# A change to a kernel

A Trainium2 kernel in raw Bass. Each change is traced through the code before it is run; then its result is given, and at the end why.

## The inputs

From the reference program:

~~~python
kernel_name = 'mk_gnn_resnorm_d2_gnn_r8_118ed0'
~~~

The reference program's inputs, by name, type and shape:

~~~text
x: float32 [6250, 256]
src: int32 [106250]
dst: int32 [106250]
edge_weight: float32 [106250]
edge_weight_n2: float32 [106250]
L0_gnn_gamma: float32 [256]
L0_gnn_beta: float32 [256]
L0_gnn_W_in: float32 [256, 256]
L0_gnn_b_in: float32 [256]
L0_gnn_W_out: float32 [256, 256]
L0_gnn_b_out: float32 [256]
L0_gnn_W_x2i: float32 [512, 512]
L0_gnn_b_x2i: float32 [512]
L0_gnn_W_h2h: float32 [256, 512]
L1_gnn_weight: float32 [256, 256]
L1_gnn_bias: float32 [256]
~~~

## The kernel

This version passes the check below. Parts that the changes do not touch are left out, as marked.

~~~python
import concourse.bass as bass
import concourse.mybir as mybir
from contextlib import ExitStack
P = 128
N, D, E = 6250, 256, 106250
NT = -(-N // P)
NTP = NT + 1
FULL = N // P
TAIL = N - FULL * P
CPG = 4
GE = CPG * P
NG = -(-(E // GE + NT) // 8) * 8
NG_PLAIN = -(-(-(-E // GE)) // 8) * 8
NC = NG * CPG
NM = NG_PLAIN * CPG
NX = NC - NM
UR = 256
NU = E // UR + NT
RW = 4
SUMS = 258
MW = 260
# ... lines 22 to 24 left out
FIRST = 23
GATES = 3
RING = 4
# ... lines 28 to 45 left out
def need(engine, semaphore, value):
    if not isinstance(value, int) or value > 0:
        engine.wait_ge(semaphore, value)
def is_tile(t):
    return not isinstance(t, int) or 0 <= t < NT
def over_tiles(engine, step, after=0, lag=1, turn=2):
    peeled = -(-lag // turn)
    for t in range(turn * peeled):
        step(t, t % turn)
    with engine.Fori(peeled, FULL // turn) as i:
        for s in range(turn):
            step(turn * i + s, s)
    for t in range(FULL, FULL + 1 + after):
        step(t, t % turn)
def gnn_program(nc, x, src, dst, edge_weight, edge_weight_n2, gamma, beta, w_in, b_in, w_out, b_out,
                w_x2i, b_x2i, w_h2h, w_l1, b_l1, out):
    ctx = ExitStack()
    with ctx:
# ... lines 64 to 71 left out
        S = Semaphores()
# ... lines 73 to 79 left out
        node_a = sb("node_a", [P, NTP, D])
        node_c = sb("node_c", [P, NTP, MW])
        X_AT = RING * CPG * MW + 2 * NC
        work = sb("work", [P, X_AT + 4160])
        def area(at, shape, dt=F32):
            n = 1
            for d in shape:
                n *= d
            v = work[:, at:at + n]
            if len(shape) == 2:
                v = v.rearrange("p (a b) -> p a b", b=shape[1])
            elif len(shape) == 3:
                v = v.rearrange("p (a b c) -> p a b c", b=shape[1], c=shape[2])
            return v if dt == F32 else v.bitcast(dt)
# ... lines 94 to 96 left out
        win, mask, scan, rank, half_win, half_unit, upper_half, win_b = (part_c(k) for k in range(8))
        mask_i, scan_i = mask.bitcast(I32), scan.bitcast(I32)
        win_m, scan_m, rank_m, half_win_m, upper_m = (v[:, 0:NM] for v in (win, scan, rank, half_win, upper_half))
        mask_im, scan_im = mask_i[:, 0:NM], scan_i[:, 0:NM]
        kept, rest_cnt = sb("kept", [P, NX]), sb("rest_cnt", [P, NTP // 2])
# ... lines 102 to 117 left out
        w1 = sb("w1", [P, 2, D])
# ... lines 119 to 122 left out
        eps_c = sb("eps_c", [P, 1])
        dev = sb("dev", [P, 2])
        ident, ones, upper = sb("ident", [P, P]), sb("ones", [P, P]), sb("upper", [P, P])
        iota = sb("iota", [P, P])
        iota_w = sb("iota_w", [P, NTP])
# ... lines 128 to 131 left out
        cnt, ends, starts = sb("cnt", [P, NTP]), sb("ends", [P, NTP]), sb("starts", [P, NTP])
        alig, aligi = sb("alig", [P, NTP]), sb("aligi", [P, NTP], I32)
# ... lines 134 to 150 left out
        zeros = sb("zeros", [P, 1, MW])
        stage = sb("stage", [P, RING, CPG], I32)
        bn6, mv, rstd = sb("bn6", [P, 2, 6]), sb("mv", [P, 4, 2]), sb("rstd", [P, 4, 1])
        mv_all, rstd_all = kept[:, 0:2 * NT].rearrange("p (t k) -> p t k", k=2), kept[:, 2 * NT:3 * NT]
        big = area(0, [RING, CPG, MW])
        hot_at = RING * CPG * MW
        hot = area(hot_at, [2, CPG, P])
        hot_b = [area(hot_at + 1024 + k * GE, [CPG, P]) for k in range(2)] + [v.rearrange("p (a b) -> p a b", b=P) for v in (bio_b, bx_b)]
        hot_w = area(hot_at + 1024, [2, CPG, P])
# ... lines 160 to 162 left out
        cx, cg, ct = (area(extra + a, [n]) for a, n in ((0, D), (D, 3 * D), (4 * D, D)))
        pair = area(hot_at + 2048, [RING, 4, MW])
        gates_in = columns[:, 8 * D:8 * D + GATES * 4 * D].rearrange("p (k n) -> p k n", k=GATES)
# ... lines 166 to 172 stand in the diff
        last_hot = [hot[:, k, :, :] for k in range(2)] + [area(hot_at + 2304 + k * GE, [CPG, P]) for k in range(LAST_HOTS - 2)]
        last_rows = [big[:, k, :, 0:D] for k in range(RING)] + [area(hot_at + 2304 + (LAST_HOTS - 2) * GE, [CPG, D])] + [
# ... lines 175 to 179 left out
        in_sums = node_a[:, :, :].rearrange("p t d -> p (t d)").rearrange("p (k n) -> p k n", k=2)
# ... lines 181 to 186 stand in the diff
        def halves(v):
            return v.rearrange("p (k n) -> p k n", k=2)
        def bank(name, n=1):
            return ctx.enter_context(nc.psum_tensor(name, [P, n * 2 * D], F32))
        banks23, banks67 = bank("ps23", 2), bank("ps67", 2)
# ... lines 192 to 197 stand in the diff
            return v.rearrange("(o n) -> o n", o=1)
        edges = ((src, raw_si, "ends_loaded"), (dst, raw_di, "ends_loaded"),
                 (edge_weight, raw[2], "weight_loaded"), (edge_weight_n2, raw[3], "weight_loaded"))
        PLAIN, ALL = NG_PLAIN // RING, NG // RING
        PAIRS = NU // 2
        PAIRS_T = PAIRS // (PLAIN - FIRST)
        PACKED = NTP // 2
# ... lines 205 to 212 left out
        SQUARED = SUMMED + 1 + FULL // 4
        SHIFTS = SQUARED + 5
# ... lines 215 to 220 stand in the diff
            sp.wait_ge(S["pads_set"], 1)
# ... lines 222 to 239 left out
            sp.wait_ge(S["lows"], 1)
# ... lines 241 to 251 left out
            sp.dma_start(xt[0:TAIL, :], x[FULL * P:N, :]).then_inc(S["xt_loaded"], 16)
# ... lines 253 to 275 left out
            def out_turn(i):
                for s in range(RING):
                    out_loads(RING * i + s, s)
                    if s == 2 and is_tile(i):
                        sp.wait_ge(S["c_h"], i + 1)
                        sp.wait_ge(S["c_turned"], i + 1)
                        if isinstance(i, int) and i + 1 == FULL:
                            sp.dma_start(cx[0:TAIL, :], x[FULL * P:N, :]).then_inc(S["cx_loaded"], 16)
                        elif is_tile(i + 1):
                            sp.dma_start(cx, x[bass.ds((i + 1) * P, P), :]).then_inc(S["cx_loaded"], 16)
                    if s == 3 and is_tile(i):
                        sp.wait_ge(S["c_sum"], i + 1)
                        sp.dma_start(gate_rows[bass.ds(i * P, P), :], cg).then_inc(S["c_stored"], 16)
# ... lines 289 to 299 left out
            with sp.If(general):
                for k in range(RING):
                    sp.wait_ge(S[f"sent{k}"], 16 * CPG * ALL)
# ... lines 303 to 313 left out
            def gates_load(t, s):
# ... lines 315 to 317 left out
                if isinstance(t, int) and t == FULL:
                    sp.dma_start(gates_in[0:TAIL, s, 3 * D:4 * D], x[FULL * P:N, :]).then_inc(S[f"gates_load{s}"], 16)
# ... lines 320 to 323 left out
            sp.dma_start(const_b.rearrange("p k n -> p (k n)"),
                         const_rows.rearrange("(o k) n -> o (k n)", o=1).broadcast_to([P, 4 * D])).then_inc(S["const_moved"], 16)
            def x1_store(k, n=SPAN):
                sp.wait_ge(S["x1_made"], k * SPAN + n)
                sp.dma_start(x1_table[bass.ds(k * (SPAN * P), n * P), :].rearrange("(t p) d -> p t d", p=P),
                             node_c[:, bass.ds(k * SPAN, n), 0:D]).then_inc(S["x1_stored"], 16)
# ... lines 330 to 338 left out
                x1_store(k)
# ... lines 340 to 356 stand in the diff
            link = Chain(pool, S["constants"])
            nc.gpsimd.memset(ones[:, :], 1.0)
# ... lines 359 to 370 left out
            nc.gpsimd.memset(node_a[:, :, :], 0.0).then_inc(S["constants"], 1)
            pool.wait_ge(S["flagged"], 1)
            general = nc.gpsimd.value_load(flag[0:1, 0:1], min_val=0, max_val=1)
            with pool.If(general):
                pool.wait_ge(S["re_cleared"], 16 * (NG // 16))
                with pool.Fori(0, NC // RING) as i:
                    pool.wait_ge(S["re_staged"], i + 1)
                    pool.sem_inc(S["may"], 1)
# ... lines 379 to 382 left out
            def gather(table, tag, lo, hi):
                with pool.Fori(lo, hi) as i:
                    for s in range(RING):
                        pool.wait_ge(S[f"{tag}_staged"], RING * i + s + 1)
                        pool.sem_inc(S["may"], 1)
# ... lines 388 to 392 left out
            pool.sem_inc(S["may"], 1)
# ... lines 394 to 400 left out
                        pool.sem_inc(S["may"], 1)
# ... lines 402 to 406 left out
            pool.sem_inc(S["may"], 1)
# ... lines 408 to 416 left out
                pool.sem_inc(S["may"], 1)
# ... lines 418 to 425 left out
                pool.sem_inc(S["may"], 1)
                nc.gpsimd.tensor_tensor(y, y, xn[:, s % 2, :], ALU.add).then_inc(S["e_y"], 1)
            over_tiles(pool, x_and_new, turn=SPAN)
            pool.wait_ge(S["x1_ready"], 1)
            pool.sem_inc(S["may"], 1)
            pool.wait_ge(S["back_kept"], 2 * PAIRS)
            pool.sem_inc(S["may"], 1)
# ... lines 433 to 436 left out
                    pool.sem_inc(S["may"], 1)
# ... lines 438 to 442 left out
        def _(act):
# ... lines 444 to 470 left out
                act.sem_inc(S["may"], 1)
                nc.scalar.activation(xs[0:p, s, 0:n * D], xs[0:p, s, 0:n * D], ACT.Square).then_inc(S["x_sq"], 1)
            def in_scale(i, s):
                act.wait_ge(S[f"in_rows{s}"], (i + 1) * 16 * CPG)
                act.sem_inc(S["may"], 1)
                for j in range(CPG):
                    last = nc.scalar.activation(big[:, s, j, 0:D], big[:, s, j, 0:D], ACT.Copy,
                                                scale=carried[:, bass.ds((RING * i + s) * CPG + j, 1), 1])
# ... lines 479 to 484 left out
                act.sem_inc(S["may"], 1)
# ... lines 486 to 521 left out
            def out_turn(i, tiles):
                for s in range(RING):
                    g = RING * i + s
                    act.wait_ge(S["out_mm"], g + 1)
                    need(act, S[f"sent{s}"], i * 16 * CPG)
                    act.sem_inc(S["may"], 1)
                    for j in range(CPG):
                        b = ps[2 * (s % 2) + j // 2]
                        last = nc.scalar.activation(big[:, s, j, 0:D], b[:, (j % 2) * D:(j % 2 + 1) * D], ACT.Copy,
                                                    scale=carried[:, bass.ds(g * CPG + j, 1), 0])
                    last.then_inc(S["out_msg"], 1)
                    if s == 0 and tiles:
                        act.wait_ge(S["c_turned"], i + 1)
                        need(act, S["c_mm"], i)
                        nc.scalar.activation(ct, ps[6][:, 0:D], ACT.Copy).then_inc(S["c_out"], 1)
# ... lines 537 to 550 left out
                act.sem_inc(S["may"], 1)
# ... lines 552 to 557 left out
            act.sem_inc(S["may"], 1)
# ... lines 559 to 573 left out
            def gates_step(t, s):
                r = 1 - s
                if is_tile(t):
                    need(act, S["e_turned"], t - 1)
                    act.sem_inc(S["may"], 1)
                    nc.scalar.activation(node_rows[:, s, :], tile_of(node_c, t), ACT.Copy).then_inc(S["e_rows"], 1)
                if is_tile(t - 1):
# ... lines 581 to 583 left out
                    nc.scalar.activation(st[:, r, 2:4, :], halves(ps[r][:, 0:D]), ACT.Copy).then_inc(S["e_out"], 1)
                if is_tile(t - 3):
# ... lines 586 to 590 left out
                    nc.scalar.activation(in_sums[:, :, bass.ds((t - 3) * P, P)], halves(zeros[:, 0, 0:D]), ACT.Copy).then_inc(S["in_cleared"], 1)
            def deviation(k, n=SPAN):
                act.wait_ge(S["y_stats"], k + 1)
                act.sem_inc(S["may"], 1)
                nc.scalar.activation(rstd_all[:, bass.ds(k * SPAN, n)], mv_all[:, bass.ds(k * SPAN, n), 1], ACT.Sqrt,
                                     bias=eps_c[:, :]).then_inc(S["y_dev"], 1)
# ... lines 597 to 608 left out
            def square_pair(k, s, p=P, n=2):
                act.wait_ge(S["x1_shifted"], k + 1)
                act.sem_inc(S["may"], 1)
# ... lines 612 to 614 left out
                    square_pair(2 * i + s, s)
# ... lines 616 to 634 stand in the diff
            pe.wait_ge(S["widest"], 1)
            nc.tensor.matmul(ps[6][:, 0:1], ones[:, :], widest[:, :], start=True, stop=True).then_inc(S["widest"], 1)
# ... lines 637 to 643 stand in the diff
            def by_chunk(v):
# ... lines 645 to 658 left out
            def turn(to, v, half, turned):
# ... lines 660 to 667 left out
            pe.wait_ge(S["lows"], 1)
# ... lines 669 to 681 left out
            def in_turn(i, after=None):
                for s in range(RING):
                    in_mm(i, s)
                    if after:
                        after(i, s)
            def x_sum(i, s):
                pe.wait_ge(S[f"xs_loaded{s}"], 16 * i)
                nc.tensor.matmul(ps[0][:, :], ones[:, :], xs[:, s, :], start=isinstance(i, int) and s == 0, stop=False).then_inc(S["x_used"], 1)
# ... lines 690 to 696 left out
            def last_square_sums(i, s):
                if s < 2:
                    x_square_sum(i, s)
                elif s == 2:
                    pe.wait_ge(S["x_sq"], XPAIRS + 1)
                    nc.tensor.matmul(ps[1][:, 0:D], ones[0:TAIL, :], xs[0:TAIL, 0, 0:D], start=False, stop=True).then_inc(S["x_sq_used"], 1)
# ... lines 703 to 707 left out
            nc.tensor.matmul(ps[0][:, 0:D], ones[0:TAIL, :], xt[0:TAIL, :], start=False, stop=True).then_inc(S["x_sum"], 1)
# ... lines 709 to 715 stand in the diff
            for i in range(X_SHIFT + 1, RANKED - 1):
                in_turn(i, x_square_sum)
# ... lines 718 to 775 left out
            def out_turn(i, tiles, first=False):
                for s in range(RING):
# ... lines 778 to 789 stand in the diff
                        for k in range(2):
                            last = nc.tensor.transpose(ps[6][:, k * P:(k + 1) * P], cx[:, k * P:(k + 1) * P], ident[:, :])
                        last.then_inc(S["c_turned"], 1)
                    if s == 1 and tiles:
                        pe.wait_ge(S["c_out"], i + 1)
                        need(pe, S["c_sum"], i)
                        for k in range(2):
                            last = nc.tensor.matmul(ps[7][:, :], ct[:, k * P:(k + 1) * P], wh[:, k, :], start=k == 0, stop=k == 1)
                        last.then_inc(S["c_mm"], 1)
# ... lines 799 to 893 left out
            for k in range(2):
                last = nc.tensor.matmul(ps[7][:, 0:D], mean_t[:, k, :], w1[:, k, :], start=k == 0, stop=k == 1)
# ... lines 896 to 909 stand in the diff
            V = nc.vector
# ... lines 911 to 937 left out
            with dve.If(general):
# ... lines 939 to 960 left out
                with dve.Fori(0, NTP) as w:
# ... lines 962 to 964 left out
                    V.tensor_copy(cnt[:, bass.ds(w, 1)], scan[:, NC - 1:NC])
                    chain(V.tensor_tensor(mask, scan, mask, ALU.mult))
# ... lines 967 to 973 stand in the diff
                sub(V.tensor_tensor(starts[:, :], ends[:, :], alig[:, :], ALU.subtract))
                sub(V.scalar_tensor_tensor(basew[:, :], starts[:, :], -1.0, ps[6][:, 0:NTP], ALU.add, ALU.add))
# ... lines 976 to 979 left out
                def hand(i):
                    need(dve, S["re_put"], i * 16 * RING)
                    dve.sem_inc(S["may"], 1)
# ... lines 983 to 1051 left out
            dve.sem_inc(S["lows"], 1)
# ... lines 1053 to 1059 left out
            link(V.tensor_copy(carried[:, :, 2], scan_i))
# ... lines 1061 to 1066 stand in the diff
                mean_of(mean_b, ps[0])
            def x_shift(i, s):
                def run():
# ... lines 1070 to 1072 left out
                    V.tensor_tensor(v, v, mean, ALU.subtract).then_inc(S["x_shifted"], 1)
                return run
            def x_shift_last():
                dve.wait_ge(S["x_sq_used"], XPAIRS - RING + 1)
                V.tensor_tensor(xs[0:TAIL, 0, 0:D], xt[0:TAIL, :], mean_b[0:TAIL, :], ALU.subtract).then_inc(S["x_shifted"], 1)
# ... lines 1078 to 1102 left out
            def scale_product(c):
                dve.wait_ge(S["prep_mm"], 3 + c)
                for k in range(2):
# ... lines 1106 to 1114 stand in the diff
                v = V.value_load(low_two[0:1, bass.ds(2 * i + s // 2, 1)], min_val=0, max_val=((N - P) << LOW_BITS) + N - P)
                return [(v & ((1 << LOW_BITS) - 1)).with_bounds(min_val=0, max_val=N - P),
                        (v >> LOW_BITS).with_bounds(min_val=0, max_val=N - P)]
            def add_in(g, s, low):
                dve.wait_ge(S["in_mm"], g + 1)
# ... lines 1120 to 1129 stand in the diff
                    if s == 0 and not first:
                        lows = two_lows(i - 1, 2)
                    elif s % 2:
                        lows = two_lows(i, s - 1)
                    if not (first and s == 0):
                        add_in(g - 1, (s - 1) % RING, lows[(s - 1) % 2])
                        if not (last and s > 0):
                            dve.sem_inc(S["may"], 1)
                            stage_in(g + RING - 1, (s - 1) % RING)
                    for step in steps[1:]:
                        step()
                    if between and s == 2:
                        between()
            def in_start(lo):
                dve.sem_inc(S["may"], 1)
                for s in range(RING):
                    stage_in(lo * RING + s, s)
            def in_end(hi):
                add_in(hi * RING - 1, RING - 1, two_lows(hi - 1, 2)[1])
# ... lines 1149 to 1165 stand in the diff
                        dve.wait_ge(S["base_chain"], w * 2 + n + 1)
                        do().then_inc(S["base_chain"], 1)
                    return run
# ... lines 1169 to 1175 left out
            dve.sem_inc(S["rank_chain"], 1)
            dve.wait_ge(S["low_tabs"], 32)
            lows = low_tab[:, :].rearrange("p (n u) -> p n u", u=2)
# ... lines 1179 to 1182 left out
            with dve.Fori(1, X_SHIFT) as i:
                in_turn(i, in_order(rank_steps(3 * i - 3) + rank_steps(3 * i - 2) + rank_steps(3 * i - 1)))
# ... lines 1185 to 1191 stand in the diff
                V.tensor_scalar(aligi[:, PACKED:NTP], aligi[:, 0:PACKED], 12, None, ALU.logical_shift_right)
                link(V.tensor_scalar(aligi[:, 0:PACKED], aligi[:, 0:PACKED], 4095, None, ALU.bitwise_and))
# ... lines 1194 to 1199 left out
            def upper_apart():
                link(V.tensor_tensor(unit, unit, rank_m, ALU.subtract))
                link(V.tensor_tensor(unit, unit, upper_m, ALU.mult))
            def ranks_joined():
# ... lines 1204 to 1210 stand in the diff
                link(V.tensor_tensor_scan(ends[:, :], alig[:, :], alig[:, :], 0.0, ALU.add, ALU.max))
                link(V.tensor_tensor(starts[:, :], ends[:, :], alig[:, :], ALU.subtract))
# ... lines 1213 to 1229 left out
            def row_tables():
# ... lines 1231 to 1236 left out
                V.tensor_scalar(pair_row[:, :], iota_u[0:1, :].rearrange("p (q u) -> p q u", u=2)[:, :, 0], starts[0:1, 0:1],
# ... lines 1238 to 1244 stand in the diff
                link(V.tensor_copy(four_wins[:, :], wins_f[:, :]))
# ... lines 1246 to 1280 left out
            def first_slots():
                dve.wait_ge(S["base_chain"], 2 * NTP + 1)
# ... lines 1283 to 1285 left out
            def clear_weights():
# ... lines 1287 to 1298 stand in the diff
                V.tensor_scalar(hot_flat(h)[:, 0:GE], place_b[:, h, :], pcol[:, :], None, ALU.is_equal).then_inc(S["out_hot"], 1)
                need(dve, S[f"sent{s}"], i * 16 * CPG)
                dve.sem_inc(S["may"], 1)
# ... lines 1302 to 1319 stand in the diff
                        need(dve, S["c_stored"], i * 16)
                        row = cg[:, 2 * D:3 * D]
                        chain(V.tensor_tensor(row, cx, scale_b[:, :], ALU.mult))
                        V.tensor_tensor(row, row, mean_b[:, :], ALU.add).then_inc(S["c_h"], 1)
# ... lines 1324 to 1332 stand in the diff
                out_turn(i, True)
            n = PLAIN - NT
# ... lines 1335 to 1340 stand in the diff
                win_x, m = ps[6][:, 0:NX], bio_b[:, NX:2 * NX]
# ... lines 1342 to 1348 left out
                with dve.Fori(0, NTP) as w:
                    chain = Chain(dve, S["re_base"], 2 * NTP + 7 + 2 * w)
# ... lines 1351 to 1358 stand in the diff
            dve.wait_ge(S["w_turned"], 1)
            V.tensor_copy(in_w[:, :], ps[6][:, 0:NT])
            V.memset(node_c[:, low_tiles:NTP, :], 0.0).then_inc(S["sums_zeroed"], 1)
            for k in range(RING):
                dve.wait_ge(S[f"sent{k}"], 16 * CPG * PLAIN)
            with dve.If(general):
# ... lines 1365 to 1374 stand in the diff
                return [((v >> (WIN_BITS * u)) & ((1 << WIN_BITS) - 1)).with_bounds(min_val=0, max_val=NT) for u in of]
# ... lines 1376 to 1380 left out
            def both_turn(i, first=False, last=False):
                for s in range(RING):
                    g, m = RING * (FIRST + i) + s, 2 * s
                    q = PAIRS_T * i + m
                    lag = not (first and s == 0)
                    if lag:
                        wins = windows(RING * i + s - 1, range(4))
# ... lines 1388 to 1393 left out
                    if s % 2 == 0:
                        lows = two_lows(FIRST + i, s)
                    add_in(g, s, lows[s % 2])
                    if not last:
# ... lines 1398 to 1408 stand in the diff
                both_turn(i)
            both_turn(PLAIN - FIRST - 1, last=True)
            wins = windows(NU // 4 - 1, range(4))
            for n in range(4):
# ... lines 1413 to 1422 stand in the diff
            dve.wait_ge(S["back_added"], NU)
            dve.sem_inc(S["sums_done"], 1)
            dve.wait_ge(S["const_moved"], 32)
            def stats(y, t, s):
                dve.wait_ge(S["e_y"], t + 1)
                need(dve, S["e_mv"], t - 1)
                dve.sem_inc(S["may"], 1)
                V.bn_stats(bn6[:, s, :], y).then_inc(S["e_bn"], 1)
            def mean_var(t, s):
                dve.wait_ge(S["e_bn"], t + 1)
                need(dve, S["mv_kept"], t - 1)
                dve.sem_inc(S["may"], 1)
                V.bn_aggr(mv[:, s, :], bn6[:, s, :]).then_inc(S["e_mv"], 1)
            def gates_step(t, s):
                r = 1 - s
                if is_tile(t - 1):
                    chain = Chain(dve, S["u_chain"], 2 * (t - 1))
                    dve.wait_ge(S["e_mm"], t)
                    need(dve, S["gates_made"], t - 2)
                    dve.sem_inc(S["may"], 1)
# ... lines 1443 to 1450 left out
                if is_tile(t - 5):
                    dve.wait_ge(S["e_mv"], t - 4)
# ... lines 1453 to 1466 left out
                dve.sem_inc(S["may"], 1)
# ... lines 1468 to 1476 left out
            now = [None]
# ... lines 1478 to 1546 left out
            def add_shift(t, n):
                bias = b1_b[:, :].rearrange("p (o d) -> p o d", o=1).broadcast_to([P, n, D])
# ... lines 1549 to 1605 left out
            for i in range(SHIFTS + FULL // 2, LAST_TURNS - 1):
                second_turn(i)
# ... lines 1608 to 1642 stand in the diff
def kernel(**inputs):
# ... lines 1644 to 1657 left out
~~~

## The check

Each version is built for the chip and then run in the instruction-level simulator with its race detector on. The run must end, and the outputs must be finite and agree with the reference within bounds. A version can fail by a data race, a semaphore race, a deadlock, NaN or inf, wrong values, a read of memory that it has not written, or a refusal by the build. The simulator fills memory that was never written with NaN and refuses most reads of bytes that still belong to an earlier tile.

## Change 1, to the kernel above

~~~diff
--- before.py
+++ after.py
@@ -166,7 +166,7 @@
         ub, gb = area(2048, [2, 2 * D]), area(3072, [2, 2 * D])
         st = area(hot_at, [2, 4, P])
         node_rows = area(hot_at + 2048, [2, D])
-        result = area(3072, [4, D])
+        result = area(0, [2 * RING, D])
         xn, hn = area(hot_at + 1024, [2, D]), area(hot_at + 1536, [2, D])
         shifted = area(hot_at + 1024, [2, 2 * D])
         mean_t = area(hot_at + 2048, [2, P])
@@ -181,6 +181,7 @@
         low_tiles = NTP // 2
         in_w_row = flat_c[0:1, low_tiles * MW:low_tiles * MW + NTP * P]
         in_w = sb("in_w", [P, NT])
+        neg_mean = in_w
         const_b = area(0, [2, 2 * D])
         def hot_flat(h):
             return hot[:, h, :, :].rearrange("p a b -> p (a b)")
@@ -192,6 +193,7 @@
         ps = [bank("ps0"), bank("ps1")] + [banks23[:, k * 2 * D:(k + 1) * 2 * D] for k in range(2)] + [bank("ps4"), bank("ps5")]
         ps += [banks67[:, k * 2 * D:(k + 1) * 2 * D] for k in range(2)]
         unit, picked = banks23[:, 0:NM], banks67[:, 0:NM]
+        numbers_in, numbers_out = banks67[:, NM:NM + P], ps[5][:, 0:P]
         def tile_of(table, t, d=D):
             return table[:, bass.ds(t, 1), 0:d].rearrange("p o d -> p (o d)")
         def row_view(v):
@@ -215,6 +217,9 @@
         XPAIRS = FULL // 2
         X_SHIFT = 1 + XPAIRS // RING
         PREP = RANKED
+        BATCHES = -(-NT // RING)
+        def batch(b):
+            return range(b * RING, min((b + 1) * RING, NT))
         block = ctx.enter_context(nc.Block())
         @block.sync
         def _(sp):
@@ -340,17 +345,17 @@
             x1_store(SPANS - 1, SPAN + 1)
             sp.wait_ge(S["x1_stored"], 16 * SPANS)
             sp.sem_inc(S["x1_ready"], 1)
-            def result_store(t, s):
-                sp.wait_ge(S["result"], t + 1)
-                if isinstance(t, int) and t == FULL:
+            for b in range(BATCHES):
+                t, r = b * RING, b % 2 * RING
+                sp.wait_ge(S["result"], b + 1)
+                if b < BATCHES - 1:
+                    sp.dma_start(out[t * P:(t + RING) * P, :].rearrange("(t p) d -> p t d", p=P),
+                                 result[:, r:r + RING, :]).then_inc(S[f"result_stored{b % 2}"], 16)
+                else:
                     for lo, hi in ((0, TAIL // 16 * 16), (TAIL // 16 * 16, TAIL)):
-                        sp.dma_start(out[FULL * P + lo:FULL * P + hi, :], result[lo:hi, s, :]).then_inc(S[f"result_stored{s}"], 16)
-                else:
-                    sp.dma_start(out[bass.ds(t * P, P), :], result[:, s, :]).then_inc(S[f"result_stored{s}"], 16)
-            over_tiles(sp, result_store, turn=4)
-            sp.wait_ge(S["result_stored0"], 16 * (FULL // 4 + 2))
-            for s in range(1, 4):
-                sp.wait_ge(S[f"result_stored{s}"], 16 * (FULL // 4))
+                        sp.dma_start(out[t * P + lo:t * P + hi, :], result[lo:hi, r, :]).then_inc(S[f"result_stored{b % 2}"], 16)
+            sp.wait_ge(S["result_stored0"], 16 * (BATCHES // 2 + 2))
+            sp.wait_ge(S["result_stored1"], 16 * (BATCHES // 2))
             sp.wait_ge(S["zero_rows"], 16 * NTP)
         @block.gpsimd
         def _(pool):
@@ -616,19 +621,22 @@
             square_pair(FULL // 2, 0, TAIL, 1)
             act.wait_ge(S["d_var"], 1)
             nc.scalar.activation(scale_b[:, :], scale_b[:, :], ACT.Sqrt).then_inc(S["d_var"], 1)
-            act.wait_ge(S["second_done"], 1)
-            def second_step(t, s):
-                if is_tile(t):
-                    act.wait_ge(S["e_mm"], NT + t - 1)
-                    act.sem_inc(S["may"], 1)
-                    nc.scalar.activation(st[:, s % 2, 0:2, :], halves(tile_of(node_a, t)), ACT.Copy).then_inc(S["e_out"], 1)
-                if is_tile(t - 3):
-                    r = (s - 3) % 4
-                    act.wait_ge(S["e_mv"], NT + t - 2)
-                    need(act, S["result"], t - 6)
-                    act.sem_inc(S["may"], 1)
-                    nc.scalar.activation(rstd[:, r, :], mv[:, r, 1:2], ACT.Sqrt, bias=eps_c[:, :]).then_inc(S["l_dev"], 1)
-            over_tiles(act, second_step, 3, lag=7, turn=4)
+            def last_deviation(b):
+                act.wait_ge(S["e_mv"], NT + batch(b)[-1] + 1)
+                act.sem_inc(S["may"], 1)
+                ts = slice(batch(b)[0], batch(b)[-1] + 1)
+                nc.scalar.activation(rstd_all[:, ts], mv_all[:, ts, 1], ACT.Sqrt, bias=eps_c[:, :]).then_inc(S["l_dev"], 1)
+            def last_normalise(b):
+                act.wait_ge(S["l_rstd"], b + 1)
+                need(act, S[f"result_stored{b % 2}"], b // 2 * 16)
+                act.sem_inc(S["may"], 1)
+                for t in batch(b):
+                    last = nc.scalar.activation(result[:, t % (2 * RING), :], node_c[:, t, 0:D], ACT.Identity,
+                                                bias=neg_mean[:, t:t + 1], scale=rstd_all[:, t:t + 1])
+                last.then_inc(S["result"], 1)
+            for b in range(BATCHES):
+                last_deviation(b)
+                last_normalise(b)
         @block.tensor
         def _(pe):
             pe.wait_ge(S["constants"], 5)
@@ -637,7 +645,7 @@
             def place_sums(ready, done):
                 pe.wait_ge(ready, 1)
                 nc.tensor.matmul(ps[6][:, 0:NTP], upper[:, :], cnt[:, :], start=True, stop=True)
-                nc.tensor.matmul(ps[7][:, 0:NTP], ones[:, :], cnt[:, :], start=True, stop=True).then_inc(done, 1)
+                nc.tensor.matmul(ps[6][:, P:P + NTP], ones[:, :], cnt[:, :], start=True, stop=True).then_inc(done, 1)
             pe.wait_ge(S["flagged"], 1)
             general = nc.tensor.value_load(flag[0:1, 0:1], min_val=0, max_val=1)
             pe.wait_ge(S["weight_loaded"], 16 * 8)
@@ -709,7 +717,7 @@
             in_turn(X_SHIFT, first_square_sums)
             def tile_sums():
                 pe.wait_ge(S["counted"], 2)
-                nc.tensor.matmul(ps[7][:, 0:NU], ones[0:NT, :], mask[0:NT, 0:NU], start=True, stop=True)
+                nc.tensor.matmul(ps[6][:, 0:NU], ones[0:NT, :], mask[0:NT, 0:NU], start=True, stop=True)
                 nc.tensor.matmul(ps[2][0:1, 0:NU], spare_col[0:NT, :], mask[0:NT, 0:NU], start=True, stop=True)
                 nc.tensor.matmul(ps[3][0:1, 0:2 * D], ones[0:NT, 0:1], scan[0:NT, 0:2 * D], start=True, stop=True)
                 nc.tensor.matmul(ps[0][0:1, 0:NCH - 2 * D], ones[0:NT, 0:1], scan[0:NT, 2 * D:NCH], start=True, stop=True).then_inc(S["place_sums"], 1)
@@ -778,12 +786,15 @@
                     g, h = RING * i + s, s % 2
                     if not (first and s == 0):
                         out_mm(g, h)
-                    pe.wait_ge(S["w_hot"], g + 1)
-                    pe.wait_ge(S["out_carried"], g + 1)
-                    need(pe, S["w_added"], g - 1)
-                    for j in range(CPG):
-                        last = nc.tensor.matmul(ps[4 + h][0:1, 0:P], big[:, s, j, D + 1:D + 2], hot_w[:, h, j, :], start=j == 0, stop=j == CPG - 1)
-                    last.then_inc(S["w_mm"], 1)
+                    if s % 2:
+                        pe.wait_ge(S["w_hot"], g + 1)
+                        pe.wait_ge(S["out_carried"], g + 1)
+                        need(pe, S["w_added"], g - 1)
+                        for k in range(2):
+                            for j in range(CPG):
+                                last = nc.tensor.matmul(ps[4][0:1, k * P:(k + 1) * P], big[:, s - 1 + k, j, D + 1:D + 2], hot_w[:, k, j, :],
+                                                        start=j == 0, stop=j == CPG - 1)
+                            last.then_inc(S["w_mm"], 1)
                     if s == 0 and tiles:
                         pe.wait_ge(S["cx_loaded"], (i + 1) * 16)
                         need(pe, S["c_out"], i)
@@ -896,14 +907,13 @@
             last.then_inc(S["shift_mm"], 1)
             for i in range(SQUARED + 4, LAST_TURNS):
                 second_turn(i)
-            def second_step(t, s):
-                if is_tile(t):
-                    pe.wait_ge(S["e_out"], NT + t + 1)
-                    pe.wait_ge(S["e_y"], NT + t - 1)
-                    for k in range(2):
-                        last = nc.tensor.matmul(ps[2 + s][:, 0:D], st[:, s, k, :], w1[:, k, :], start=k == 0, stop=k == 1)
-                    last.then_inc(S["e_mm"], 1)
-            over_tiles(pe, second_step)
+            pe.wait_ge(S["second_done"], 1)
+            for t in range(NT):
+                if t >= 8:
+                    pe.wait_ge(S["e_y"], NT + t - 7)
+                for k in range(2):
+                    last = nc.tensor.matmul(ps[t % 8][:, 0:D], node_a[:, t, k * P:(k + 1) * P], w1[:, k, :], start=k == 0, stop=k == 1)
+                last.then_inc(S["e_mm"], 1)
         @block.vector
         def _(dve):
             link = Chain(dve, S["dve_chain"])
@@ -967,7 +977,7 @@
                     chain(V.tensor_tensor(rank, rank, mask, ALU.add))
                 dve.sem_inc(S["re_counted"], 1)
                 dve.wait_ge(S["re_sums"], 1)
-                sub(V.tensor_copy(aligi[:, :], ps[7][:, 0:NTP]))
+                sub(V.tensor_copy(aligi[:, :], ps[6][:, P:P + NTP]))
                 sub(V.tensor_scalar(aligi[:, :], aligi[:, :], ~(GE - 1), None, ALU.bitwise_and))
                 sub(V.tensor_scalar(alig[:, :], aligi[:, :], float(GE), None, ALU.add))
                 sub(V.tensor_tensor_scan(ends[:, :], alig[:, :], alig[:, :], 0.0, ALU.add, ALU.max))
@@ -1061,6 +1071,7 @@
             V.memset(rank_m, 0.0)
             link(V.tensor_scalar(upper_m, win_m, float(PACKED), None, ALU.is_ge))
             link(V.scalar_tensor_tensor(half_win_m, upper_m, -float(PACKED), win_m, ALU.mult, ALU.add))
+            V.tensor_copy(numbers_in, iota[:, :])
             link(V.tensor_scalar(unit, upper_m, 4095.0, 1.0, ALU.mult, ALU.add))
             def x_mean():
                 dve.wait_ge(S["x_sum"], 1)
@@ -1106,9 +1117,9 @@
                     last = V.tensor_scalar(wx[:, 2 * c + k, :], ps[1 + 2 * k][:, :], dev[:, k:k + 1], None, ALU.mult)
                 link(last)
                 dve.sem_inc(S["w_scaled"], 1)
-            def hot_in(g, s):
+            def hot_in(g, s, numbers):
                 need(dve, S["in_mm"], g - 1)
-                V.tensor_tensor(hot[:, s % 2, :, :], iota[:, :].rearrange("p (o n) -> p o n", o=1).broadcast_to([P, CPG, P]),
+                V.tensor_tensor(hot[:, s % 2, :, :], numbers[:, :].rearrange("p (o n) -> p o n", o=1).broadcast_to([P, CPG, P]),
                                 place[:, bass.ds(g * CPG, CPG)].rearrange("p (c o) -> p c o", o=1).broadcast_to([P, CPG, P]),
                                 ALU.is_equal).then_inc(S["in_hot"], 1)
             def two_lows(i, s):
@@ -1120,10 +1131,10 @@
                 need(dve, S["in_added"], g)
                 o = in_sums[:, :, bass.ds(low, P)]
                 V.tensor_tensor(o, o, halves(ps[4 + s % 2][:, 0:D]), ALU.add).then_inc(S["in_added"], 1)
-            def in_turn(i, beside=(), first=False, last=False, between=None):
+            def in_turn(i, beside=(), first=False, last=False, between=None, numbers=numbers_in):
                 for s in range(RING):
                     g = RING * i + s
-                    hot_in(g, s)
+                    hot_in(g, s, numbers)
                     steps = beside[s::RING]
                     for step in steps[:1]:
                         step()
@@ -1149,17 +1160,18 @@
             def rank_steps(k):
                 def step(n, do):
                     def run():
-                        dve.wait_ge(S["rank_chain"], k * 4 + n + 1)
+                        dve.wait_ge(S["rank_chain"], k * 5 + n + 1)
                         do().then_inc(S["rank_chain"], 1)
                     return run
                 def pick():
-                    V.tensor_scalar(cnt[:, bass.ds(k, 1)], scan[:, NM - 1:NM], rest_cnt[:, bass.ds(k, 1)], None, ALU.add)
-                    return V.scalar_tensor_tensor(picked, half_win_m, iota_w[:, bass.ds(k, 1)], scan_m, ALU.is_equal, ALU.mult)
+                    V.tensor_scalar(cnt[:, bass.ds(k, 1)], picked[:, NM - 1:NM], rest_cnt[:, bass.ds(k, 1)], None, ALU.add).then_inc(S["rank_chain"], 1)
+                    dve.wait_ge(S["rank_chain"], k * 5 + 4)
+                    return V.scalar_tensor_tensor(picked, half_win_m, iota_w[:, bass.ds(k, 1)], picked, ALU.is_equal, ALU.mult)
                 return [step(0, lambda: V.scalar_tensor_tensor(picked, half_win_m, iota_w[:, bass.ds(k, 1)], unit,
                                                                ALU.is_equal, ALU.mult)),
-                        step(1, lambda: V.tensor_tensor_scan(scan_m, picked, zeros[:, 0, 0:1].broadcast_to([P, NM]), 0.0, ALU.add, ALU.max)),
+                        step(1, lambda: V.tensor_tensor_scan(picked, picked, zeros[:, 0, 0:1].broadcast_to([P, NM]), 0.0, ALU.add, ALU.max)),
                         step(2, pick),
-                        step(3, lambda: V.tensor_tensor(rank_m, rank_m, picked, ALU.add))]
+                        step(4, lambda: V.tensor_tensor(rank_m, rank_m, picked, ALU.add))]
             def base_steps(w):
                 def step(n, do):
                     def run():
@@ -1185,7 +1197,7 @@
             x_mean()
             RANKS_X = 3 * (X_SHIFT - 1)
             def counts_apart():
-                dve.wait_ge(S["rank_chain"], 4 * PACKED + 1)
+                dve.wait_ge(S["rank_chain"], 5 * PACKED + 1)
                 V.tensor_copy(mask_im, rank_m)
                 link(V.tensor_copy(aligi[:, 0:PACKED], cnt[:, 0:PACKED]))
                 V.tensor_scalar(scan_im, mask_im, 12, None, ALU.logical_shift_right)
@@ -1204,7 +1216,7 @@
                 link(V.tensor_tensor(rank_m, rank_m, unit, ALU.add))
             def tile_bases():
                 dve.wait_ge(S["place_sums"], 1)
-                link(V.tensor_copy(aligi[:, :], ps[7][:, 0:NTP]))
+                link(V.tensor_copy(aligi[:, :], ps[6][:, P:P + NTP]))
                 link(V.tensor_scalar(aligci, aligi[:, :], ~(P - 1), None, ALU.bitwise_and))
                 link(V.tensor_scalar(aligi[:, :], aligi[:, :], ~(UR - 1), None, ALU.bitwise_and))
                 link(V.tensor_scalar(alig[:, :], aligi[:, :], float(UR), None, ALU.add))
@@ -1238,7 +1250,7 @@
                                 None, ALU.min)
             def unit_tiles():
                 dve.wait_ge(S["place_sums"], 2)
-                wins = ps[7][0:1, 0:NU].rearrange("p (n u) -> p n u", u=4)
+                wins = ps[6][0:1, 0:NU].rearrange("p (n u) -> p n u", u=4)
                 link(V.tensor_copy(wins_f[:, :], wins[:, :, 3]))
                 for u in (2, 1, 0):
                     link(V.scalar_tensor_tensor(wins_f[:, :], wins_f[:, :], float(1 << WIN_BITS), wins[:, :, u], ALU.mult, ALU.add))
@@ -1287,12 +1299,15 @@
                 link(V.memset(in_w_row, 0.0))
             left = [step for w in range((FIRST - 1 - RANKED) * BASES_T, NTP) for step in base_steps(w)]
             in_turn(FIRST - 1, in_order(left + [lambda: None] * (-len(left) % 2) + [first_slots, clear_weights]), last=True)
-            def add_weights(g, h, low):
-                dve.wait_ge(S["w_mm"], g + 1)
-                need(dve, S["w_added"], g)
-                o = in_w_row[:, bass.ds(low, P)]
-                V.tensor_tensor(o, o, ps[4 + h][0:1, 0:P], ALU.add).then_inc(S["w_added"], 1)
-            def out_hots(i, s):
+            def add_weights(i, s):
+                g = RING * i + s
+                lows = two_lows(i, s)
+                dve.wait_ge(S["w_mm"], g + 2)
+                for k in range(2):
+                    need(dve, S["w_added"], g + k)
+                    o = in_w_row[:, bass.ds(lows[k], P)]
+                    V.tensor_tensor(o, o, ps[4][0:1, k * P:(k + 1) * P], ALU.add).then_inc(S["w_added"], 1)
+            def out_hots(i, s, numbers=numbers_out):
                 g, h = RING * i + s, s % 2
                 dve.wait_ge(S[f"out_load{h}"], (2 * i + s // 2 + 1) * 32)
                 need(dve, S["out_mm"], g - 1)
@@ -1302,18 +1317,18 @@
                 V.tensor_copy(big[:, s, :, D:D + RW], carried[:, bass.ds(g * CPG, CPG), :])
                 V.tensor_copy(stage[:, s, :], slot[:, bass.ds(g * CPG, CPG)]).then_inc(S["out_carried"], 1)
                 need(dve, S["w_mm"], g - 1)
-                V.tensor_tensor(hot_w[:, h, :, :], iota[:, :].rearrange("p (o n) -> p o n", o=1).broadcast_to([P, CPG, P]),
+                V.tensor_tensor(hot_w[:, h, :, :], numbers.rearrange("p (o n) -> p o n", o=1).broadcast_to([P, CPG, P]),
                                 place[:, bass.ds(g * CPG, CPG)].rearrange("p (c o) -> p c o", o=1).broadcast_to([P, CPG, P]),
                                 ALU.is_equal).then_inc(S["w_hot"], 1)
             def out_turn(i, tiles, first=False):
                 for s in range(RING):
                     g, h = RING * i + s, s % 2
-                    if not (first and s == 0):
+                    if not (isinstance(i, int) and i == 0 and s == 0):
                         out_hots(i, s)
-                    if s % 2:
-                        lows = two_lows(i, s - 1)
-                        for k in range(2):
-                            add_weights(g - 1 + k, 1 - h + k, lows[k])
+                    if s == 2:
+                        add_weights(i, 0)
+                    elif s == 0 and not first:
+                        add_weights(i - 1, 2)
                     if s == 0 and tiles:
                         chain = Chain(dve, S["c_chain"], i)
                         dve.wait_ge(S["cx_loaded"], (i + 1) * 16)
@@ -1324,9 +1339,10 @@
                     if s == 2 and tiles:
                         dve.wait_ge(S["c_mm"], i + 1)
                         V.tensor_tensor(cg[:, 0:2 * D], ps[7][:, :], bx_b, ALU.add).then_inc(S["c_sum"], 1)
-            out_hots(0, 0)
+            out_hots(0, 0, iota[:, :])
             in_end(FIRST)
             dve.wait_ge(S["in_added"], RING * FIRST)
+            link(V.tensor_copy(numbers_out, iota[:, :]))
             out_turn(0, True, first=True)
             main_slots(RING * CPG, NM)
             with dve.Fori(1, NT) as i:
@@ -1335,6 +1351,7 @@
             for i in range(n):
                 V.memset(node_c[:, i * low_tiles // n:(i + 1) * low_tiles // n, :], 0.0).then_inc(S["sums_zeroed"], 1)
                 out_turn(NT + i, False)
+            add_weights(PLAIN - 1, 2)
             with dve.If(general):
                 sub = Chain(dve, S["re_base"], 2 * NTP)
                 code, free = (bio_b[:, k * NX:(k + 1) * NX].bitcast(I32) for k in range(2))
@@ -1351,8 +1368,10 @@
                     chain(V.tensor_scalar(m, win_x, iota_w[:, bass.ds(w, 1)], diag[:, bass.ds(w, 1)], ALU.is_equal, ALU.mult))
                     chain(V.tensor_tensor(rest_code, rest_code, m, ALU.add))
                 turn_slots(Chain(dve, S["re_base"], 4 * NTP + 7), slot[:, NM:NC], rest_code, code, free)
-                with dve.Fori(PLAIN, ALL) as i:
+                out_turn(PLAIN, False, first=True)
+                with dve.Fori(PLAIN + 1, ALL) as i:
                     out_turn(i, False)
+                add_weights(ALL - 1, 2)
                 dve.wait_ge(S["w_added"], NG)
             dve.wait_ge(S["w_added"], NG_PLAIN)
             dve.sem_inc(S["w_summed"], 1)
@@ -1365,10 +1384,12 @@
                 for k in range(RING):
                     dve.wait_ge(S[f"sent{k}"], 16 * CPG * ALL)
             dve.wait_ge(S["sums_zeroed"], n + 1)
+            iota_ps = ps[7][:, 0:P]
+            link(V.tensor_copy(iota_ps, iota[:, :]))
             def hot_back(q, k, n):
                 dve.wait_ge(S[f"back_load{k}"], 16 * n)
                 need(dve, S["back_mm"], 2 * (q - RING + 1))
-                V.tensor_tensor(hot_b[k], iota[:, :].rearrange("p (o n) -> p o n", o=1).broadcast_to([P, CPG, P]),
+                V.tensor_tensor(hot_b[k], iota_ps[:, :].rearrange("p (o n) -> p o n", o=1).broadcast_to([P, CPG, P]),
                                 pair[:, k, :, D + 2:D + 3].broadcast_to([P, CPG, P]), ALU.is_equal).then_inc(S["back_hot"], 1)
             def windows(n, of, table=four_wins):
                 v = V.value_load(table[0:1, bass.ds(n, 1)], min_val=0, max_val=1 << (4 * WIN_BITS))
@@ -1398,11 +1419,11 @@
                         dve.sem_inc(S["may"], 1)
                         stage_in(g + RING, s)
                     if not (last and s == RING - 1):
-                        hot_in(g + 1, (s + 1) % RING)
+                        hot_in(g + 1, (s + 1) % RING, iota_ps)
                     if not (last and m + 1 == PAIRS_T - 1):
                         hot_back(q + 2, (m + 2) % RING, 2 * i + (m + 2) // RING + 1)
             in_start(FIRST)
-            hot_in(RING * FIRST, 0)
+            hot_in(RING * FIRST, 0, iota_ps)
             hot_back(0, 0, 1)
             both_turn(0, first=True)
             with dve.Fori(1, PLAIN - FIRST - 1) as i:
@@ -1413,10 +1434,10 @@
                 add_back(PAIRS - 2 + n // 2, RING - 2 + n // 2, n % 2, wins[n])
             with dve.If(general):
                 in_start(PLAIN)
-                in_turn(PLAIN, first=True)
+                in_turn(PLAIN, first=True, numbers=iota_ps)
                 with dve.Fori(PLAIN + 1, ALL - 1) as i:
-                    in_turn(i)
-                in_turn(ALL - 1, last=True)
+                    in_turn(i, numbers=iota_ps)
+                in_turn(ALL - 1, last=True, numbers=iota_ps)
                 in_end(ALL)
                 dve.wait_ge(S["in_added"], NG)
             dve.wait_ge(S["in_added"], NG_PLAIN)
@@ -1608,35 +1629,28 @@
             second_turn(LAST_TURNS - 1)
             dve.wait_ge(S["x1_biased"], 3 * (FULL // 2) + 2)
             dve.sem_inc(S["second_done"], 1)
-            def second_step(t, s):
-                r, two = (s - 1) % 2, (s - 2) % 4
-                if is_tile(t - 4):
-                    dve.wait_ge(S["l_dev"], t - 3)
-                    V.reciprocal(rstd[:, s, :], rstd[:, s, :]).then_inc(S["l_rstd"], 1)
-                if is_tile(t - 1):
-                    y = tile_of(node_c, t - 1)
-                    dve.wait_ge(S["e_mm"], NT + t)
-                    V.tensor_tensor(y, y, ps[2 + r][:, 0:D], ALU.add).then_inc(S["e_y"], 1)
-                if is_tile(t - 2):
-                    stats(tile_of(node_c, t - 2), NT + t - 2, two % 2)
-                if is_tile(t - 4):
-                    need(dve, S[f"result_stored{s}"], 16 * ((t - 4) // 4) if isinstance(t, int) else 16 * (now[0] - 1))
-                    dve.wait_ge(S["l_rstd"], t - 3)
-                    V.tensor_scalar(result[:, s, :], tile_of(node_c, t - 4), mv[:, s, 0:1], rstd[:, s, :],
-                                    ALU.subtract, ALU.mult).then_inc(S["result"], 1)
-                if is_tile(t - 2):
+            def last_scale(b):
+                ts = slice(batch(b)[0], batch(b)[-1] + 1)
+                dve.wait_ge(S["l_dev"], b + 1)
+                dve.sem_inc(S["may"], 1)
+                link(V.reciprocal(rstd_all[:, ts], rstd_all[:, ts]))
+                V.scalar_tensor_tensor(neg_mean[:, ts], mv_all[:, ts, 0], -1.0, rstd_all[:, ts], ALU.mult, ALU.mult).then_inc(S["l_rstd"], 1)
+            for t in range(NT + 5):
+                if t < NT:
+                    dve.wait_ge(S["e_mm"], NT + t + 1)
+                    V.tensor_tensor(node_c[:, t, 0:D], node_c[:, t, 0:D], ps[t % 8][:, 0:D], ALU.add).then_inc(S["e_y"], 1)
+                if 0 <= t - 1 < NT:
+                    dve.wait_ge(S["e_y"], NT + t)
+                    dve.wait_ge(S["e_mv"], NT + t - 2)
+                    V.bn_stats(bn6[:, (t - 1) % 2, :], node_c[:, t - 1, 0:D]).then_inc(S["e_bn"], 1)
+                if 0 <= t - 2 < NT:
                     dve.wait_ge(S["e_bn"], NT + t - 1)
-                    need(dve, S["result"], t - 5)
                     dve.sem_inc(S["may"], 1)
-                    V.bn_aggr(mv[:, two, :], bn6[:, two % 2, :]).then_inc(S["e_mv"], 1)
-            for t in range(8):
-                second_step(t, t % 4)
-            with dve.Fori(2, FULL // 4) as i:
-                now[0] = i
-                for s in range(4):
-                    second_step(4 * i + s, s)
-            for t in range(FULL, FULL + 5):
-                second_step(t, t % 4)
+                    V.bn_aggr(mv_all[:, t - 2, :], bn6[:, (t - 2) % 2, :]).then_inc(S["e_mv"], 1)
+                if t >= 7 and t % RING == 3 and t < NT + 3:
+                    last_scale(t // RING - 1)
+                if t == NT + 4:
+                    last_scale(BATCHES - 1)
 _INS = ["x", "src", "dst", "edge_weight", "edge_weight_n2", "L0_gnn_gamma", "L0_gnn_beta", "L0_gnn_W_in",
         "L0_gnn_b_in", "L0_gnn_W_out", "L0_gnn_b_out", "L0_gnn_W_x2i", "L0_gnn_b_x2i", "L0_gnn_W_h2h",
         "L1_gnn_weight", "L1_gnn_bias"]
~~~

### Trace

1. Hunks in the diff's order.
- `result` moves to `area(0, [2 * RING, D])`, which is `work` columns 0..2047.
- `neg_mean` aliases `in_w`.
- `numbers_in` is `banks67` columns 832..959, so ps[7] columns 320..447. `numbers_out` is ps[5] columns 0..127.
- `batch` and `BATCHES` are new; SP stores four tiles per DMA.
- ACT's `second_step` becomes `last_deviation` and `last_normalise`.
- `place_sums` and `tile_sums` leave ps[7] for ps[6].
- PE forms edge-weight sums in pairs, both in ps[4].
- PE's last layer reads `node_a` directly, over eight banks.
- DVE reads moved sums, takes its iota copies from PSUM, scans `picked` in place (five `rank_chain` counts), adds weights in pairs, copies `iota_ps` into ps[7], and gets a rewritten last loop.

2. Constants: NT=49, NTP=50, FULL=48, TAIL=106, NG=256, NG_PLAIN=208, NM=832, NU=464, PLAIN=52, ALL=64, PACKED=25, BATCHES=13.

3. Rank chain. `sem_inc(S["rank_chain"], 1)` gives 1. For k=0: step 0 waits 1 and leaves 2; step 1 waits 2 and leaves 3; `pick` waits 3, its count operation leaves 4, it waits `k * 5 + 4` = 4, and its second operation leaves 5; `step(4, ...)` waits 5 and leaves 6. For k=1 the first wait is 6. k=24 ends at 126, and `counts_apart` waits 5·25+1=126.
 The in-place overwrite of `picked` comes after the wait for the count read, so `cnt` gets the scan's last element. Each operation takes one tensor from PSUM, within the PSUM page's limit of one for VectorE in the Trainium skill. The dtype is four bytes.

4. Who writes `numbers_in` before `hot_in` reads it? `V.tensor_copy(numbers_in, iota[:, :])` stands before a `link` on the same queue. The printed uses of `link` (two operations, then an unlinked reader of both) show that it increments and waits. `picked` ends at column 831, so the ranks do not overwrite 832..959. Could PE write ps[7] meanwhile? Both printed writers, `place_sums` and `tile_sums`, were moved to ps[6]. The preparation matmuls of lines 718 to 775 are left out.

5. ps[6] now takes both sums. `place_sums` writes columns 0..49 and 128..177, each as one finished group, so the second start clears bits that nothing later needs. `tile_bases` and the general branch both read `ps[6][:, P:P + NTP]`. `tile_sums` then overwrites 0..463 after `counted` reaches 2. Is the base read of columns 0..49 finished by then? In the general branch it follows `starts` at once. The plain one lies in lines 1213 to 1229, left out, as does the second `counted`. `unit_tiles` reads ps[6], matching.

6. Weight pairs, first turn. DVE runs `out_hots(0, 0, iota[:, :])`, drains the in-sums, waits `in_added` 92 and only then copies `numbers_out` into ps[5], so PE's last ps[5] group has been read. At s=1, g=1, PE waits `w_hot` 2 and `out_carried` 2, then writes ps[4] columns 0..127 and 128..255, raising `w_mm` to 1 and 2. At s=2 DVE runs `out_hots(0, 2)`, needing `w_mm` ≥ 1, which frees hot_w[0], then `add_weights(0, 0)`, needing 2. At s=3 PE needs `w_added` 2, just supplied.
 Middle: DVE at turn i, s=0 needs `w_mm` 4i-1, the first group of the previous pair. PE's previous pair needed `w_hot` 4i, `out_carried` 4i and `w_added` 4i-2, all earlier in DVE's order. Then `add_weights(i - 1, 2)` supplies `w_added` 4i for PE's s=1. No cycle forms.

7. Does the later read of `big[:, s - 1 + k, j, D + 1:D + 2]` meet an overwrite? DVE rewrites slot 0 in `out_hots(i + 1, 0)`, after `add_weights(i, 0)` waited on both groups. It rewrites slot 2 after `add_weights(i, 2)`, which runs at s=0 of turn i+1. Slots 1 and 3 are protected alike, and ACT writes only 0:D.

8. Ends of the weight loop. `add_weights(PLAIN - 1, 2)` takes the last plain pair. In the general branch `out_turn(PLAIN, False, first=True)` skips only the repeated add, because the skip of `out_hots` tests `i == 0`. The later turns continue from `i - 1`, and `add_weights(ALL - 1, 2)` closes 256.

9. The removed s=0 waits on `w_hot` also stood before PE's transpose into ps[6] and, later, `c_mm` into ps[7]. Is `numbers_in` still being read then? `c_mm` is at s=1, after `out_mm(1, 1)`. Its waits are left out, but PE has by then consumed all 92 in-groups, whose `in_hot` increments mark the last `numbers_in` reads. That orders ps[7]. For ps[6], the last printed DVE read is `wins`, much earlier.

10. `iota_ps` in ps[7]: DVE's own `c_sum` reads finished `c_mm`, and `link` closes the copy before `hot_back` and `hot_in`. The general `in_turn` calls receive `numbers=iota_ps`. The bank of the back matmuls is left out; in-sums use 4 and 5.

11. PE's last loop. The old ACT copy took `node_a` verbatim, so the stationary operand is equal. PE now waits `second_done`. That increment is a sequencer one, which the PSUM page says is not completion, but the removed ACT read of `node_a` relied on the same edge; adds out of PSUM that produce `node_a` finish together with their PSUM reads. At t=8, PE waits `e_y` NT+1, so bank 0's tile 0 has been added. At t=48 it waits NT+41, tile 40, also bank 0.

12. DVE's last loop. At t=1 it waits `e_y` NT+1, then writes bn6[0]. At t=3 it waits `e_mv` NT+1, so tile 0's aggregate has released bn6[0]. At t=50 `bn_aggr` for tile 48 waits `e_bn` NT+49. `mv_all` and `rstd_all` end at column 147 of 192. `last_scale` runs at t=7, 11, ..., 51 for b=0..11, and at t=53 for b=12.

13. ACT waits `e_mv` NT+4, then produces `l_dev` 1; DVE answers with `link(reciprocal)` and `neg_mean`, giving `l_rstd` 1. ACT's Identity computes y·rstd − mean·rstd, the former expression. At b=12, `l_dev` 13 needs `e_mv` NT+49, reached at t=50. No circular wait appears, because DVE reaches each aggregate before the matching `last_scale`. `in_w` was the first layer's input weight and is rewritten only here.

14. Result slots. Batch b uses t%8 = 4(b%2)+0..3, equal to SP's `r`. Batch 2 waits `result_stored0` 16. Batch 12 waits 96, six stores. The final totals are 6+2=8 on semaphore 0 and 6 on semaphore 1, as waited. Batch 11 ends at row 6144; the tail writes 96 and 10 rows. Does area 0..2047 still hold gathered rows? `last_rows` in `big` are consumed by PE before `second_done`, and ACT's first `result` write descends from that.

15. No fault is established. The riskiest new access is PE writing all eight banks at the end, closed by `pe.wait_ge(S["second_done"], 1)` for the first eight tiles and `pe.wait_ge(S["e_y"], NT + t - 7)` afterwards. The remaining doubt is a left-out PE writer of ps[6] or ps[7] during the in-phase. The forecast is a pass.

Verdict before the run: it passes the check (chance of passing: 75 in 100).

### Result

The version passed the check. It also gave the right result on a Trainium2 chip.

## Why change 1 passed

A near version failed with a data race:

~~~text
RaceCondition: Single-core race (core 0)
WRITE(ps67) without proper synchronization with prior op READ(ps67) which is DVE instruction #60, but this WRITE is only synchronized with DVE instructions through #59.
Prior Instruction I-13472 : DVE TensorScalarPtr out=[dt.float32@cnt_set:R[DVE_tmp_13470][[50, 128], [1, 1]]] in=[dt.float32@ps67_set+831:[[1024, 128], [1, 1]], dt.float32@rest_cnt_set:R[DVE_tmp_13473][[25, 128], [1, 1]]] op0=AluOpType.add reverse0=False op1=AluOpType.bypass reverse1=False apply_transpose=False is_tensor_scalar_addr=False is_scalar_tensor_tensor=False is_tensor_tensor_scan=False negate_second_output=False 
[cut]
~~~

From that version to this one:

~~~diff
--- before.py
+++ after.py
@@ -1161,9 +1161,10 @@
                 def step(n, do):
                     def run():
-                        dve.wait_ge(S["rank_chain"], k * 4 + n + 1)
+                        dve.wait_ge(S["rank_chain"], k * 5 + n + 1)
                         do().then_inc(S["rank_chain"], 1)
                     return run
                 def pick():
-                    V.tensor_scalar(cnt[:, bass.ds(k, 1)], picked[:, NM - 1:NM], rest_cnt[:, bass.ds(k, 1)], None, ALU.add)
+                    V.tensor_scalar(cnt[:, bass.ds(k, 1)], picked[:, NM - 1:NM], rest_cnt[:, bass.ds(k, 1)], None, ALU.add).then_inc(S["rank_chain"], 1)
+                    dve.wait_ge(S["rank_chain"], k * 5 + 4)
                     return V.scalar_tensor_tensor(picked, half_win_m, iota_w[:, bass.ds(k, 1)], picked, ALU.is_equal, ALU.mult)
                 return [step(0, lambda: V.scalar_tensor_tensor(picked, half_win_m, iota_w[:, bass.ds(k, 1)], unit,
@@ -1171,5 +1172,5 @@
                         step(1, lambda: V.tensor_tensor_scan(picked, picked, zeros[:, 0, 0:1].broadcast_to([P, NM]), 0.0, ALU.add, ALU.max)),
                         step(2, pick),
-                        step(3, lambda: V.tensor_tensor(rank_m, rank_m, picked, ALU.add))]
+                        step(4, lambda: V.tensor_tensor(rank_m, rank_m, picked, ALU.add))]
             def base_steps(w):
                 def step(n, do):
@@ -1197,5 +1198,5 @@
             RANKS_X = 3 * (X_SHIFT - 1)
             def counts_apart():
-                dve.wait_ge(S["rank_chain"], 4 * PACKED + 1)
+                dve.wait_ge(S["rank_chain"], 5 * PACKED + 1)
                 V.tensor_copy(mask_im, rank_m)
                 link(V.tensor_copy(aligi[:, 0:PACKED], cnt[:, 0:PACKED]))
~~~

The near version broke in `pick`. `picked` is now scanned in place, so one step reads its last column for `cnt` and then overwrites all of it. Three things keep this right: `.then_inc(S["rank_chain"], 1)` on the count, `dve.wait_ge(S["rank_chain"], k * 5 + 4)` before the overwrite, and the five-count numbering. For k=0 the count leaves 4, the overwrite waits 4 and leaves 5, and `step(4, ...)` waits 5. Trip 24 ends at 126, which `5 * PACKED + 1` awaits.

The near version lacked that increment and wait. Its message names the unprotected read: a `TensorScalarPtr` at `ps67_set+831` adding `rest_cnt`. That is `picked[:, NM - 1:NM]`, as NM is 832. The flagged write is cut off; the one wait that the repair adds stands before the following `scalar_tensor_tensor` into `picked`, so that is the write meant. It was ordered only through instruction #59, while the read is #60. The deciding rule follows from the message and the repair: for the race detector, queue order alone does not order a DVE read before a later DVE write.

In the kernel before change 1 the count read `scan_m` while `pick` wrote `picked`, so the two did not overlap. Whether the near version would give wrong numbers on a chip: not run.

The trace in hindsight. Step 3 decided the case: it recounts 1, 2, 3, 4, 5, 6 and names the wait that separates the count read from the overwrite, the spot where the near version raced. Step 13's words for `in_w` are loose: it is filled from `ps[6]` after `w_turned`, and is not the argument `w_in`. Steps 4, 9 and 10 rested partly on left-out PE lines, step 5 on left-out DVE lines, and step 14's claim that `last_rows` is consumed before `second_done` rested on unseen second-layer lines. The result removes these doubts for the check's run, and the chip gave the right result as well. Whether that run entered the `general` branch is not shown, so steps 5 and 8 stay unsettled there.

To carry over. When a DVE scan is changed to run in place, check that every read of its result, including a one-column read that had no increment, is followed by an increment and a wait, or by an explicit drain, before a later instruction writes that buffer. Then recount the chain's stride and its final wait.
